# A change to a kernel

A Trainium2 kernel in Tile. Each change is traced through the code before it is run; then its result is given, and at the end why.

## The inputs

From the reference program:

~~~python
kernel_name = 'mk_sandwich_d1_jaxref_r4_72d827'
_drawn_inputs = setup_inputs
def setup_inputs(seed: int=0):
    np.random.seed(seed)
    _w = jnp.asarray
    def _L0_attn_setup():
        import jax, jax.numpy as jnp
        import numpy as np
        D_MODEL = 256
        NUM_HEADS = 16
        D_H = D_MODEL // NUM_HEADS
        BATCH, SEQ = (4, 512)
        key = jax.random.key(seed)
        kx, kq, kk, kv, ko = jax.random.split(key, 5)
        sigma = (2.0 / (D_MODEL + D_MODEL)) ** 0.5
        def trunc(k):
            return jax.random.truncated_normal(k, -3.0, 3.0, (D_MODEL, D_MODEL), dtype=jnp.float32) * sigma
        return {'x': jax.random.normal(kx, (BATCH, SEQ, D_MODEL), dtype=jnp.float32), 'Wq': trunc(kq), 'Wk': trunc(kk), 'Wv': trunc(kv), 'Wo': trunc(ko)}
    _L0_attn_in = _L0_attn_setup()
    def _L0_ffn_setup():
        import jax, jax.numpy as jnp
        import numpy as np
        ALPHA = 1.702
        LIMIT = 7.0
        TOP_K = 2
        key = jax.random.key(seed)
        ks = jax.random.split(key, 4)
        B, S, H, E, I = (2, 256, 256, 8, 512)
        return {'hidden_states': jax.random.normal(ks[0], (B, S, H), jnp.float32), 'router_weight': jax.random.normal(ks[1], (E, H), jnp.float32), 'router_bias': jnp.zeros((E,), jnp.float32), 'gate_up_proj': jax.random.normal(ks[2], (E, H, 2 * I), jnp.float32) * 0.02, 'gate_up_bias': jnp.zeros((E, 2 * I), jnp.float32), 'down_proj': jax.random.normal(ks[3], (E, I, H), jnp.float32) * 0.02, 'down_bias': jnp.zeros((E, H), jnp.float32)}
    _L0_ffn_in = _L0_ffn_setup()
    _d = {'L0_attn_x': _L0_attn_in['x'], 'L0_attn_Wq': _L0_attn_in['Wq'], 'L0_attn_Wk': _L0_attn_in['Wk'], 'L0_attn_Wv': _L0_attn_in['Wv'], 'L0_attn_Wo': _L0_attn_in['Wo'], 'L0_ffn_router_weight': _L0_ffn_in['router_weight'], 'L0_ffn_router_bias': _L0_ffn_in['router_bias'], 'L0_ffn_gate_up_proj': _L0_ffn_in['gate_up_proj'], 'L0_ffn_gate_up_bias': _L0_ffn_in['gate_up_bias'], 'L0_ffn_down_proj': _L0_ffn_in['down_proj'], 'L0_ffn_down_bias': _L0_ffn_in['down_bias']}
    _x0 = _d['L0_attn_x']
    _d['L0_attn_x'] = jax.random.normal(jax.random.fold_in(jax.random.key(seed), 1), (8, 1024, 256), dtype=_x0.dtype)
    del _x0
    return _d
def setup_inputs(seed=0):
    import zlib
    import numpy as np
    out = dict(_drawn_inputs(seed))
    spreads = {'L0_ffn_router_bias': (0.0, 0.486),
     'L0_ffn_gate_up_bias': (0.0, 0.1),
     'L0_ffn_down_bias': (0.0, 0.1)}
    factors = {}
    for name, (base, spread) in spreads.items():
        noise = np.random.default_rng([zlib.crc32(name.encode()), seed]).standard_normal(out[name].shape)
        drawn = base * np.exp(spread * noise) if base else spread * noise
        out[name] = jnp.asarray(drawn.astype(out[name].dtype))
    for name, factor in factors.items():
        out[name] = (out[name] * factor).astype(out[name].dtype)
    return out
~~~

## The kernel

This version passes the check below. Parts that the changes do not touch are left out, as marked.

~~~python
import itertools
from collections import deque
from contextlib import ExitStack
import concourse.bass as bass
import concourse.tile as tile
from concourse import mybir
from concourse.bass import ds, ts
from concourse.masks import make_identity
from concourse._compat import with_exitstack
F32 = mybir.dt.float32
AF = mybir.ActivationFunctionType
ALU = mybir.AluOpType
AX = mybir.AxisListType
PSUM = bass.MemoryType.PSUM
P = 128
# ... lines 16 to 19 left out
def piece(pe=0.0, dve=0.0, act=0.0, pool=0.0, after=0):
    return (pe, dve, act, pool), after
class Job:
    def __init__(self, gen, now):
        self.gen = gen
        self._next(now)
    def _next(self, now):
        got = next(self.gen, None)
        self.done = got is None
# ... lines 29 to 34 left out
    live = list(gens)
# ... lines 36 to 55 left out
):
    nc = tc.nc
    B, S, D = x.shape
    H = 16
    DH = D // H
    HS = 32
    HG = P // HS
    NG = H // HG
    VS = DH + 1
    KT = D // P
    NB = S // P
    QC = 512
    NC = S // QC
# ... lines 69 to 72 left out
    NT = B * S // TB
    NTB = TB // P
    I32 = mybir.dt.int32
    TOPK = 2
    TS = 256
    TN = TS // P
    R = B * S + TS
# ... lines 80 to 82 left out
    NTILES = FULL + HALVES
# ... lines 84 to 91 left out
    small = ctx.enter_context(tc.tile_pool(name="small", bufs=4))
# ... lines 93 to 120 left out
    before = const.tile([P, P], F32, name="before")
# ... lines 122 to 144 left out
    wT = {
# ... lines 146 to 150 left out
    slots = const.tile([P, NT, TOPK, NTB], I32, name="slots")
# ... lines 152 to 154 left out
    routed = []
# ... lines 156 to 177 left out
    def load_x(b):
        xt = x_buffer(f"x_{b}")[:, : NB * D].rearrange("p (n d) -> p n d", n=NB)
        for t in range(NB // NTB):
            nc.sync.dma_start(out=xt[:, ts(t, NTB), :], in_=x_t[b * (NB // NTB) + t])
        return xt
    xs = {0: load_x(0)}
# ... lines 184 to 203 left out
    def loaded(ap, most, engine=mybir.EngineType.SP):
# ... lines 205 to 208 left out
    def slot_rows(at, n=TN):
        return xs_dram[ds(at, n * P), :].rearrange("(n p) d -> p n d", p=P)
    def blocks(i):
        return TN if i < FULL else 1
    def fill_tails():
# ... lines 214 to 217 left out
        for e in range(E):
            at = loaded(itail[0:1, e : e + 1], E * R)
            apart(nc.sync.dma_start(out=slot_rows(at), in_=zeros), "xs")
    LATE = 4
# ... lines 222 to 231 left out
    def table(nr):
        yield piece(dve=0.8)
# ... lines 234 to 237 left out
        most = taken
# ... lines 239 to 242 left out
        else:
            spare = tp.tile([P, KT, QC], F32, tag="aT0", name=f"spare_{nr}")
            most = spare[:, 1, 5 * NTILES - E : 5 * NTILES]
# ... lines 246 to 259 left out
        yield piece(dve=0.6)
        nf = tp.tile([P, NT + 1, E], F32, tag="nf", name=f"nf_{nr}")
        nc.vector.tensor_copy(nf, ni)
        yield piece(dve=0.7)
        if not first_ones:
            over = spare[:, 0, : NT * E].rearrange("p (r e) -> p r e", e=E)
# ... lines 266 to 284 left out
        yield piece(pe=0.6, dve=0.2, after=3 if first_ones else 5)
        ps = bank([P, 3], F32, name=f"segps_{nr}")
# ... lines 287 to 295 left out
        yield piece(pe=0.3, dve=0.9, after=2)
        ps = bank([P, 3], F32, name=f"firstps_{nr}")
# ... lines 298 to 314 left out
        at = tp.tile([P, 1], F32, tag="at", name=f"at_{nr}")
# ... lines 316 to 320 left out
        yield piece(dve=1.0)
# ... lines 322 to 328 left out
        if not first_ones:
            yield piece(dve=0.9)
            nc.vector.tensor_tensor(alone[:, 1:2], at, ends[:, 1:2], ALU.add)
            left = spare[:, 1, :NTILES]
# ... lines 333 to 340 left out
        yield piece(pe=0.5, dve=0.6, after=2 if first_ones else 5)
        ps = bank([P, 2, NTILES], F32, name=f"tabps_{nr}")
# ... lines 343 to 353 left out
            some = tp.tile([P, 1], F32, tag="some", name=f"some_{nr}")
# ... lines 355 to 431 left out
        yield piece(dve=0.2)
# ... lines 433 to 436 left out
        yield piece(pool=1.1, after=1)
# ... lines 438 to 453 left out
    tp = ctx.enter_context(tc.tile_pool(name="tables", bufs=1))
    ap2 = ctx.enter_context(tc.tile_pool(name="attn2", bufs=2))
    ps_b = ctx.enter_context(tc.tile_pool(name="ps_b", bufs=3, space=PSUM))
# ... lines 457 to 461 left out
    with ExitStack() as attn:
        ap0 = attn.enter_context(tc.tile_pool(name="attn0", bufs=1))
# ... lines 464 to 470 left out
        uns, xnTs = {}, {}
# ... lines 472 to 478 left out
        def fill(i):
            in_order(nc.gpsimd.memset(qPs[i], 0.0))
            in_order(nc.gpsimd.memset(kPs[i], 1.0))
# ... lines 482 to 494 left out
        def begin():
# ... lines 496 to 513 left out
            xnTs[0] = ap0.tile([P, KT, S], F32, tag="xnT", name="xnT_0")
# ... lines 515 to 541 left out
            for name in ("q", "k"):
                uns[0, 0, name] = ap0.tile(
                    [P, S], F32, tag=f"un{name}", name=f"un{name}_0_0"
                )
            fill(0)
            got = all_of(steps[0])
            for kt in range(KT):
# ... lines 549 to 551 left out
            xn = apply(0, *got)
            got = all_of(steps[1])
            for kt in range(KT):
                weights("k", wr["k"], kt)
            for kt in range(KT):
                turn_x(0, 0, xn, kt)
            xn = apply(1, *got)
            for t in range(NC):
                if t:
                    for kt in range(KT):
# ... lines 562 to 564 left out
                spread(0, ts(t, QC))
            for mx in mxs:
                in_order(nc.gpsimd.memset(mx, NEG))
# ... lines 568 to 570 left out
            for i in range(1, NU):
                fill(i)
            return wr
        def others(wr):
# ... lines 575 to 582 left out
            for name in ("v", "o"):
                for kt in range(KT):
# ... lines 585 to 587 left out
            ps = bank([P, KT, E], F32, name="rps")
            for kt in range(KT):
                nc.tensor.transpose(ps[:, kt, :], rwr[:, ts(kt, P)], ident[:E, :E])
# ... lines 591 to 597 left out
            nc.sync.dma_start(
                out=bias_dram[:, :, : 2 * FT].rearrange("e p c -> p e c"), in_=bias
            )
            for e in range(E):
# ... lines 602 to 629 stand in the diff
                    vps[b % 2][:, ts(n2, 2), : H * VS].rearrange(
                        "p n (h c) -> p n h c", c=VS
                    )[:, :, :, :DH],
                    ps.rearrange("p n (h d) -> p n h d", d=DH),
                )
        def project_chunk(b, g2, name, c):
            ps = bank([P, QC], F32, name=f"pj{name}_{b}_{g2}_{c}")
            for kt in range(KT):
                nc.tensor.matmul(
                    ps, lhsT=wT[name][:, kt, ts(g2, P)], rhs=xnTs[b][:, kt, ts(c, QC)],
                    start=(kt == 0), stop=(kt == KT - 1),
                )
            nc.scalar.copy(uns[b, g2, name][:, ts(c, QC)], ps)
        def project(b, g2):
            for name in ("q", "k"):
                uns[b, g2, name] = ap0.tile(
# ... lines 646 to 652 stand in the diff
            row = qPs[u % NU].rearrange("(h r) (a n s) -> h r a n s", r=HS, n=TN, s=D)
            for a in range(S // (TN * D) if u >= NU else 0):
                nc.sync.dma_start(out=row[:, DH, a], in_=zeros[:HG, :, :D])
            for name, dsts in (("q", qPs), ("k", kPs)):
# ... lines 657 to 662 left out
        assert n == 4 and NC == 2
        WHOLE, EDGE, TWO = range(3)
        MAXIMA = [
            (TWO, [(1, 0, 2 * P), (5, 1, 2 * P)]), (EDGE, [(3, 0, QC)]), (EDGE, [(7, 1, QC)]),
            (WHOLE, [(4, 0, QC)]), (WHOLE, [(5, 0, QC)]), (TWO, [(0, 0, P), (2, 0, 3 * P)]),
            (TWO, [(4, 1, P), (6, 1, 3 * P)]), (WHOLE, [(6, 0, QC)]), (WHOLE, [(7, 0, QC)]),
        ]
        K = len(MAXIMA)
        LAG = K + 2
# ... lines 672 to 683 left out
        assert len(CELLS) == K and all(sum(w for *_, w in cells) == QC for cells in CELLS)
        ends_at = {max(k for k in range(K) if p in {c[0] for c in CELLS[k]}): p for p in range(len(PARTS))}
        def maxima_tiles(u):
            b, g = divmod(u, NG)
            qP, kP = qPs[u % NU], kPs[u % NU]
            mx = mxs[u % 2]
            edges = {}
            def rows():
                yield piece(dve=0.3)
                nc.vector.tensor_reduce(
                    nm.rearrange("p (h i) -> p h i", i=NB), mx, AX.X, ALU.max, negate=True,
# ... lines 695 to 697 left out
                for s in range(P // HS):
                    nc.vector.transpose(nmT[:, ts(s, HS)], nm[ts(s, HS), :])
                yield piece()
                for hh in range(HG):
                    nc.sync.dma_start(
# ... lines 703 to 705 left out
                        in_=nmT[ts(hh, NB), :],
                    )
            left = [K + NB // 2]
            def counted_off():
                left[0] -= 1
                if not left[0]:
                    rows_of[u] = start(urgent, rows())
            def pair_of_heads(k, pair):
                kind, tiles = MAXIMA[k]
                ps = ps_a.tile([P, 2, QC], F32, tag="a", name=f"sa_{u}_{k}_{pair}")
                blocks = ps.rearrange("p h (b k) -> p h b k", k=P)
                heads = ts(pair, 2)
                def score(hh, part):
                    i, c, w = tiles[part]
                    at = sum(t[2] for t in tiles[:part])
                    r = ds((2 * pair + hh) * HS, HS)
                    nc.tensor.matmul(
                        ps[:, hh, ds(at, w)], lhsT=qP[r, ts(i, P)], rhs=kP[r, ds(c * QC, w)],
                        start=True, stop=True,
                    )
                scores = [
                    (tiles[part][2], [
                        lambda hh=hh, part=part: score(hh, part) for hh in range(2)
                    ])
                    for part in range(len(tiles))
                ]
                def reduce():
                    i, c, w = tiles[0]
                    if kind == EDGE:
                        nc.vector.tensor_reduce(
                            mx[:, heads, i, 0:1], ps[:, :, : 3 * P], AX.X, ALU.max
                        )
                    elif kind == WHOLE:
                        nc.vector.tensor_reduce(mx[:, heads, i, 2:3], ps, AX.X, ALU.max)
                    elif w == P:
                        nc.vector.tensor_reduce(
                            mx[:, heads, tiles[1][0], 0:1], ps[:, :, P : 3 * P], AX.X, ALU.max
                        )
                    else:
                        nc.vector.tensor_reduce(
                            mx[:, heads, i : tiles[1][0] + 1 : n, 0], blocks[:, :, 0:4:2, :],
                            AX.X, ALU.max,
                        )
# ... lines 749 to 760 stand in the diff
                    edges[i] = ap2.tile([P, HG, 2, P], F32, tag="edge", name=f"edge_{u}_{i}")
                return edges[i]
            def masked_edges(i):
                d = edges.pop(i)
                yield piece(pool=1.25)
                in_order(nc.gpsimd.affine_select(
                    out=d, in_=d, compare_op=ALU.is_ge, fill=NEG,
# ... lines 768 to 778 stand in the diff
        def values_tiles(u):
            b, g = divmod(u, NG)
            qP, kP, vp = qPs[u % NU], kPs[u % NU], vps[b % 2]
            state = {}
            def pair_of_heads(k, pair, own):
# ... lines 784 to 786 left out
                if own:
                    both = ps_a.tile([P, 2, QC], F32, tag="a", name=f"sb_{u}_{k}_{pair}")
                    banks = [both[:, hh, :] for hh in range(2)]
                else:
                    banks = [
                        bank([P, QC], F32, name=f"sb_{u}_{k}_{2 * pair + hh}") for hh in range(2)
                    ]
                def score(hh, at, j, q0, w):
                    r = ds((2 * pair + hh) * HS, HS)
                    nc.tensor.matmul(
                        banks[hh][:, ds(at, w)], lhsT=kP[r, ts(j, P)], rhs=qP[r, ds(q0, w)],
                        start=True, stop=True,
                    )
                scores, at = [], 0
                for _, j, q0, w in CELLS[k]:
                    scores.append((w, [
                        lambda hh=hh, a=(at, j, q0, w): score(hh, *a) for hh in range(2)
                    ]))
                    at += w
                def exps():
                    if own:
                        nc.scalar.activation(pT[:, ts(pair, 2), :], both, AF.Exp)
                        return
                    for hh in range(2):
                        nc.scalar.activation(pT[:, 2 * pair + hh, :], banks[hh], AF.Exp)
                return scores, exps
            def masked(k):
                at = 0
                for _, j, q0, w in CELLS[k]:
                    if q0 == j * P:
                        d = state[k][:, :, ds(at, P)]
                        in_order(nc.gpsimd.affine_select(
                            out=d, in_=d, compare_op=ALU.is_ge, fill=0.0,
                            base=0, pattern=[[0, HG], [1, P]], channel_multiplier=-1,
                        ))
                    at += w
            def weighted(part):
                base, width = PARTS[part]
                cells = []
                for k in range(K):
                    at = 0
                    for of, j, q0, w in CELLS[k]:
                        if of == part:
                            cells.append((k, at, j, q0 - base, w))
                        at += w
                cells.sort(key=lambda cell: cell[2:])
                av = bank([P, width], F32, name=f"av_{u}_{part}")
                for nth, (k, at, j, q0, w) in enumerate(cells):
                    for hh in range(HG):
                        nc.tensor.matmul(
                            av[ds(hh * HS, HS), ds(q0, w)],
                            lhsT=vp[:, j, ds((g * HG + hh) * VS, HS)],
                            rhs=state[k][:, hh, ds(at, w)],
# ... lines 840 to 842 left out
                for k in list(state):
                    if k < last or last == K - 1:
                        del state[k]
                def turned():
                    if not part:
                        while divided and not divided[-1][0]:
                            emit(urgent, divided[-1][1])
                        avs_of[0] = ap2.tile([P, S], F32, tag="avs", name=f"avs_{u}", bufs=1)
                    nc.vector.transpose(avs_of[0][:, ds(base, width)], av)
                    credit[1] -= 0.2 + width / 960
                    if part == len(PARTS) - 1 or not part and g == NG - 1:
                        chunks = (0, 1) if g < NG - 1 else (min(part, 1),)
# ... lines 855 to 859 left out
        avs_of, divided, added = [None], [], set()
        aTs, finishes, turned_x = {}, [], set()
        def normalize(u, chunks, avs, mark):
# ... lines 863 to 872 left out
            rec = ap2.tile([P, NC, nb], F32, tag="rec", name=f"rec_{u}_{chunks[0]}", bufs=1)
# ... lines 874 to 878 left out
            if len(chunks) < NC:
                ph = ph.to_broadcast([P, NC, nb, DH])
            put = nc.gpsimd.tensor_tensor(
                pk.rearrange("p (s c d) -> p c s d", c=NC, d=DH), ph,
                rec.to_broadcast([P, NC, nb, DH]), ALU.mult,
# ... lines 884 to 886 left out
            yield piece(dve=0.65, after=3)
            avn = ap2.tile([P, QC], F32, tag="avn", name=f"avn_{u}_{chunks[0]}", bufs=1)
            nc.vector.transpose(avn, pk)
            yield piece(after=1)
# ... lines 891 to 896 left out
            if g == NG - 1:
                for c in chunks:
                    finishes.append(start(back, finish(b, c)))
        def finish(b, c):
            last = b == B - 1
            aT = aTs.pop((b, c))
            nth = b * NC + c
            while nth > 1 and nth - 2 not in turned_x:
                yield piece(after=1)
            copy = nc.vector.tensor_copy if last and c == 0 else nc.scalar.copy
            y = ap2.tile([P, NTB, D], F32, tag="y", name=f"y_{b}_{c}")
            for n2 in range(NTB // 2):
                yield piece(pe=1.75, act=0.6, after=0 if n2 else 2)
                ps = bank([P, 2, D], F32, name=f"yps_{b}_{c}_{n2}")
                for k in range(2):
                    for kt in range(KT):
                        nc.tensor.matmul(
                            ps[:, k, :], lhsT=aT[:, kt, ts(n2 * 2 + k, P)], rhs=wT["o"][:, kt, :],
                            start=(kt == 0), stop=(kt == KT - 1),
                        )
                copy(y[:, ts(n2, 2), :], ps)
            yield piece(after=1)
# ... lines 919 to 922 left out
            for n in range(NTB):
                add = (y[:, n, :], y[:, n, :], xs[b][:, c * NTB + n, :], ALU.add)
# ... lines 925 to 932 left out
            added.add(nth)
            yield piece(after=2)
            nc.sync.dma_start(out=x1_dram[b * NC + c], in_=y)
            while nth > 1 and not finishes[nth - 2].done:
                yield piece(after=1)
            yield from route(nth, y, last)
        def normed(dst, src):
            mv, rstd = yield from ln_steps(src, NTB)
            yield piece(dve=0.2, after=2)
# ... lines 942 to 946 left out
            for n in range(NTB):
                yield piece(act=0.55, after=0 if n else 1)
                nc.scalar.activation(
                    dst[:, n, :D], src[:, n, :], AF.Identity,
                    bias=shift[:, n : n + 1], scale=rstd[:, n : n + 1],
                )
            yield piece(after=1)
        def route(t, x1, last):
            xn = ap2.tile([P, NTB, XD], F32, tag="xn2", name=f"xn2_{t}")
            if t >= NT - TN - 1:
                yield from normed(xn, x1)
            else:
                mv, rstd = yield from ln_steps(x1, NTB)
                for n in range(NTB):
                    yield piece(pool=1.25)
                    ln_apply(xn[:, n, :D], x1[:, n, :], mv, rstd, n, nc.gpsimd)
            turned_x.add(t)
            more = 1 if last else 0
            xT = ap2.tile([P, KT, TB], F32, tag="xT", name=f"xT_{t}", bufs=1)
            for kt in range(KT):
                yield piece(pe=0.5, act=0.6, after=0 if kt else 2)
                ps = bank([P, NTB, P], F32, name=f"x2ps_{t}_{kt}")
                for n in range(NTB):
                    nc.tensor.transpose(ps[:, n, :], xn[:, n, ts(kt, P)], ident)
                nc.scalar.copy(xT[:, kt, :], ps.rearrange("p n c -> p (n c)"))
            yield piece(pe=0.6, act=0.3, after=1 + 2 * more)
            ps = bank([P, P], F32, name=f"lpsT_{t}")
            for kt in range(KT):
                for n in range(NTB):
                    nc.tensor.matmul(
                        ps[ds(n * HS, HS), :], lhsT=rw32[:, kt, :], rhs=xT[:, kt, ts(n, P)],
                        start=(kt == 0), stop=(kt == KT - 1),
                    )
            lgT = ap2.tile([P, P], F32, tag="lgT", name=f"lgT_{t}")
            nc.scalar.copy(lgT, ps)
            yield piece(pe=0.2, dve=0.2, after=1 + more)
            lps = bank([P, NTB, HS], F32, name=f"lps_{t}")
            nc.tensor.transpose(lps.rearrange("p n r -> p (n r)"), lgT, ident)
            lg = ap2.tile([P, NTB, E], F32, tag="lg", name=f"lg_{t}")
            nc.vector.tensor_tensor(lg, lps[:, :, :E], rbias, ALU.add)
            yield piece(dve=0.4)
            mx = small.tile([P, NTB], F32, tag="lmx", name="lmx")
            nc.vector.tensor_reduce(mx, lg, AX.X, ALU.max)
            nc.vector.tensor_tensor(
                lg, lg, mx.unsqueeze(2).to_broadcast([P, NTB, E]), ALU.subtract
            )
            yield piece(act=0.25, after=1)
# ... lines 994 to 997 left out
            yield piece(dve=0.6, after=1)
            sm = small.tile([P, NTB], F32, tag="lsm", name="lsm")
            nc.vector.tensor_reduce(sm, sc, AX.X, ALU.add)
            nc.vector.reciprocal(sm, sm)
            nc.vector.tensor_tensor(
                sc, sc, sm.unsqueeze(2).to_broadcast([P, NTB, E]), ALU.mult
            )
            rank = ap2.tile([P, NTB, E], F32, tag="rank", name=f"rank_{t}")
            s_j = sc.unsqueeze(2).to_broadcast([P, NTB, E, E])
            s_e = sc.unsqueeze(3).to_broadcast([P, NTB, E, E])
            gt = ap2.tile([P, NTB, E, E], F32, tag="gt", name=f"gt_{t}", bufs=1)
            ge = ap2.tile([P, NTB, E, E], F32, tag="ge", name=f"ge_{t}", bufs=1)
            yield piece(dve=0.85)
            nc.vector.tensor_tensor(gt, s_j, s_e, ALU.is_gt)
            nc.vector.tensor_tensor(ge, s_j, s_e, ALU.is_ge)
            for nth, (dst, with_it, op) in enumerate((
                (gt, upper, ALU.mult), (ge, lower, ALU.mult), (ge, gt, ALU.add),
            )):
                yield piece(pool=0.8, after=0 if nth else 1)
                in_order(nc.gpsimd.tensor_tensor(dst, dst, with_it, op))
            yield piece(dve=0.45, after=3)
            nc.vector.tensor_reduce(rank, ge, AX.X, ALU.add)
            yield piece(dve=0.5)
            is_r = ap2.tile([P, TOPK, NTB, E], F32, tag="is_r", name=f"is_r_{t}")
            chosen = ap2.tile([P, NTB, E], F32, tag="chosen", name=f"chosen_{t}")
            for r in range(TOPK):
                nc.vector.tensor_scalar(is_r[:, r], rank, float(r), None, ALU.is_equal)
            nc.vector.tensor_scalar(chosen, rank, float(TOPK), None, ALU.is_lt)
            yield piece(pe=0.6, dve=0.2, after=1 + 4 * more)
# ... lines 1027 to 1035 left out
            slot = ap2.tile([P, NTB, E], F32, tag="slot", name=f"slot_{t}")
            nc.vector.tensor_tensor(slot, counted[:, 0], region, ALU.add)
            nth = len(routed)
            routed.append(t)
            so_far = counts[:, nth, :]
            for n in range(NTB):
                nc.vector.tensor_tensor(slot[:, n, :], slot[:, n, :], so_far, ALU.add)
                after = counts[:, nth + 1, :]
                if n + 1 < NTB:
                    after = small.tile([P, E], F32, tag="after", name="after")
                nc.vector.tensor_tensor(after, so_far, counted[:, 1, n, :], ALU.add)
                so_far = after
            for of, dst in ((slot, slots), (sc, chosen_w)):
# ... lines 1049 to 1053 left out
                if dst is slots:
                    sf = ap2.tile([P, TOPK, NTB], F32, tag="sf", name=f"sf_{t}")
                    nc.vector.tensor_reduce(sf, pick, AX.X, ALU.add)
                    nc.vector.tensor_copy(slots[:, t], sf)
                else:
                    nc.vector.tensor_reduce(chosen_w[:, t], pick, AX.X, ALU.add)
# ... lines 1060 to 1065 left out
            nc.vector.tensor_reduce(xn[:, :, D + 1], first_of, AX.X, ALU.add)
            for r in range(TOPK):
                for n in range(NTB):
                    yield piece(pool=1.1, after=0 if last and (n or r) else 1)
# ... lines 1070 to 1075 left out
                    apart(put, "xs")
# ... lines 1077 to 1081 left out
        urgent, due, back = [], [], []
        rows_of = {}
        now = 0
        credit = [0.0] * 4
        def start(kind, gen):
            job = Job(gen, now)
            kind.append(job)
            return job
        def emit(kind, job):
# ... lines 1091 to 1137 stand in the diff
                    emit(kind, job)
        early = {}
        def load_early():
            flat = x_buffer("early")
            for i in range(IN_X):
                early[i] = flat[:, ts(i, XS)].rearrange("p (n d) -> p n d", n=TN)
                at = loaded(tables[NT - LATE][:, 1, i : i + 1], E * R)
                ahead_of(nc.sync.dma_start(out=early[i], in_=slot_rows(at)), "xs")
        engines = mybir.EngineType
        with tc.manual_schedule(
# ... lines 1148 to 1154 stand in the diff
                emit(due, more)
            jobs["v"] = start(due, values(0))
            UNITS = B * NG
            first, second = None, None
            behind, evacs = deque(), deque()
            def weights_due(s):
                while behind and behind[0][0] <= s:
                    _, of, part = behind.popleft()
# ... lines 1163 to 1170 stand in the diff
            for s in range(UNITS * K + LAG):
                u, k = divmod(s, K)
                u2, k2 = divmod(s - LAG, K)
                if k == 0:
                    first = maxima_tiles(u) if u < UNITS else None
                if k2 == 0:
                    second = values_tiles(u2) if u2 >= 0 else None
# ... lines 1178 to 1205 stand in the diff
                a = [first[0](k, pair) for pair in range(2)] if first else []
                v = [second[0](k2, pair, not first) for pair in (1, 0)] if second else []
                low = [*(a[0][0] if a else []), *(v[1][0] if v else [])]
                high = [*(v[0][0] if v else []), *(a[1][0] if a else [])]
                strips, at = [deque(high), deque(low)], [0, 0]
                while any(strips):
                    of = min((of for of in range(2) if strips[of]), key=lambda of: at[of])
                    columns, heads = strips[of].popleft()
# ... lines 1214 to 1232 stand in the diff
                        behind.append((s + 1, second, ends_at[k2]))
                if first:
                    first[1](k)
# ... lines 1236 to 1247 stand in the diff
                else:
# ... lines 1249 to 1254 stand in the diff
            weights_due(UNITS * K + LAG)
            evacuate()
            fourth.clear()
            free[0] = True
    def pool(name, bufs, **where):
        return ctx.enter_context(
            tc.tile_pool(name=name, bufs=bufs, reuse_waits="tile", **where)
# ... lines 1262 to 1269 left out
    def first_weights(i):
        tab = tables[NT - LATE if i < EARLY else NT]
        e = loaded(tab[:, 0, i : i + 1], E - 1)
        wg = m3.tile([P, KT, 2 * FF], F32, tag="wg", name=f"wg_{i}")
# ... lines 1274 to 1277 left out
    def load_tile(i):
        tab = tables[NT - LATE if i < EARLY else NT]
        xs_sb = early.pop(i, None)
        if xs_sb is None:
            at = loaded(tab[:, 1, i : i + 1], E * R)
            xs_sb = m4.tile([P, TN, XD], F32, tag="xs", name=f"xs_{i}")
            n = blocks(i)
            load = nc.sync.dma_start(out=xs_sb[:, :n, :], in_=slot_rows(at, n))
            if i < EARLY:
                ahead_of(load, "xs")
        if i not in begun:
            first_weights(i)
        e, wg = begun.pop(i)
# ... lines 1291 to 1300 left out
    def turned(i, xs_sb):
        ps = ps_x.tile([P, KT, TS], F32, tag="x", name=f"xtps_{i}")
        nb = blocks(i)
        for kt in range(KT):
            for n in range(nb):
                nc.tensor.transpose(ps[:, kt, ts(n, P)], xs_sb[:, n, ts(kt, P)], ident)
        xT = m2.tile([P, KT, TS], F32, tag="xsT", name=f"xsT_{i}")[:, :, : nb * P]
        nc.scalar.copy(xT, ps[:, :, : nb * P])
        far = m4.tile([P, TN], F32, tag="far", name=f"far_{i}")[:, :nb]
        xs_sb = xs_sb[:, :nb, :]
        nc.vector.tensor_scalar(
            far, xs_sb[:, :, D], float(B * S * TOPK), float(i * (TS + 1)), ALU.is_ge, ALU.mult
# ... lines 1313 to 1318 left out
        return xT
    def quarter(i, f, xT, wg, bs, act):
        w = blocks(i) * P
        ps = ps_gu.tile([P, 2, TS], F32, tag="gu", name=f"gu_{i}_{f}")
        for half in range(2):
            for kt in range(KT):
                nc.tensor.matmul(
                    ps[:, half, :w],
                    lhsT=wg[:, kt, ds(half * FF + f * P, P)],
                    rhs=xT[:, kt, :],
                    start=(kt == 0), stop=(kt == KT - 1),
                )
            if half == 0 and i + AHEAD < EARLY:
                pump(0.6, 0.0, 0.6, 0.35)
        gt = m3.tile([P, TS], F32, tag="gate", name=f"gate_{i}_{f}")[:, :w]
        nc.vector.tensor_scalar(gt, ps[:, 0, :w], bs[:, f : f + 1], LIMIT, ALU.add, ALU.min)
        sg = m3.tile([P, TS], F32, tag="sig", name=f"sig_{i}_{f}")[:, :w]
        nc.scalar.activation(sg, gt, AF.Sigmoid, scale=ALPHA)
# ... lines 1337 to 1385 left out
        def like(pool, tag, name, bufs=2):
# ... lines 1387 to 1401 left out
        of = results(t * TB * TOPK)
# ... lines 1403 to 1464 left out
    def tile_alone(i):
        xs_sb, wg, bs, wd = load_tile(i)
        xT = turned(i, xs_sb)
        act = m2.tile([P, FT, TS], F32, tag="act", name=f"act_{i}")
        last = None
        for f in range(FT):
            now = quarter(i, f, xT, wg, bs, act)
# ... lines 1472 to 1479 left out
    with tc.manual_schedule(engines={engines.PE, engines.DVE, engines.Activation}):
# ... lines 1481 to 1484 left out
        for i in range(IN_X, 2 * IN_X):
            at = loaded(tables[NT - LATE][:, 1, i : i + 1], E * R)
            early[i] = m4.tile([P, TN, XD], F32, tag="xs", name=f"xs_{i}")
            ahead_of(nc.sync.dma_start(out=early[i], in_=slot_rows(at)), "xs")
        xTs = {0: turned(0, loads[0][0])}
        behind, left = None, None
        waiting = deque()
        ready = 0
# ... lines 1493 to 1505 left out
        full = -1
        for nth, i in enumerate(order):
# ... lines 1508 to 1513 left out
            xT = xTs.pop(i)
            act = m2.tile([P, FT, TS], F32, tag="act", name=f"act_{i}")
            for f in range(FT):
# ... lines 1517 to 1519 left out
                left = now_left
# ... lines 1521 to 1545 left out
            ):
                waiting.append(ready)
                ready += 1
            if waiting and len(ends) < 2:
                work = both(waiting.popleft())
                next(work)
                wait = 2 if full < FULL - 3 else 1.5 if full < FULL - 1 else 1.625
                ends.append((full + wait, work))
# ... lines 1554 to 1557 left out
        while ends and ends[0][1] in stepped:
            an_end(NTILES)
        later = {*again, *waiting}
# ... lines 1561 to 1573 left out
        for r in [*waiting, *range(ready, NT)]:
# ... lines 1575 to 1583 left out
_OUTS = [((8, 1024, 256), "float32")]
def kernel(**inputs):
# ... lines 1586 to 1606 left out
    got = tuple(r.results[0][f"out_{i}_dram"] for i in range(len(_OUTS)))
    return got[0]
~~~

## The check

Each version is built for the chip and then run in the instruction-level simulator with its race detector on. The run must end, and the outputs must be finite and agree with the reference within bounds. A version can fail by a data race, a semaphore race, a deadlock, NaN or inf, wrong values, a read of memory that it has not written, or a refusal by the build. The simulator fills memory that was never written with NaN and refuses most reads of bytes that still belong to an earlier tile. Tile gives a tile its slot at its first write; tiles of one tag take their slots in the order in which the code first writes them, while other ready work may be reordered; a deadlock over slots is found when the kernel is built.

## Change 1, to the kernel above

~~~diff
--- before.py
+++ after.py
@@ -602,28 +602,35 @@
                 nc.sync.dma_start(
                     out=bias_dram[e, :, 2 * FT :], in_=down_b[e].partition_broadcast(P)
                 )
-        def prep(b):
+        def prep(b, until):
+            while b not in xs:
+                yield piece(after=1)
             xt = xs[b]
-            xnT = ap0.tile([P, KT, S], F32, tag="xnT", name=f"xnT_{b}")
-            xnTs[b] = xnT
             for t in range(NB // NTB):
                 mv, rstd = yield from ln_steps(xt[:, ts(t, NTB), :], NTB)
                 xn = ap3.tile([P, NTB, D], F32, tag="xn", name=f"xn_{b}_{t}")
                 for n in range(NTB):
                     yield piece(pool=1.25)
                     ln_apply(xn[:, n, :], xt[:, t * NTB + n, :], mv, rstd, n, nc.gpsimd)
+                while not until.done:
+                    yield piece(after=1)
+                if not t:
+                    xnTs[b] = xnT = ap0.tile([P, KT, S], F32, tag="xnT", name=f"xnT_{b}")
                 for kt in range(KT):
                     yield piece(pe=0.5, act=0.6, after=0 if kt else 2)
                     turn_x(b, t, xn, kt)
+                turned_xn[b] += 1
+        turned_xn = {0: NC}
         def values(b):
-            xnT = xnTs[b]
             for n2 in range(NB // 2):
+                while turned_xn[b] <= n2 * 2 // NTB:
+                    yield piece(after=1)
                 yield piece(pe=1.75, act=0.6, after=0 if n2 else 1)
                 ps = bank([P, 2, D], F32, name=f"vps_{b}_{n2}")
                 for k in range(2):
                     for kt in range(KT):
                         nc.tensor.matmul(
-                            ps[:, k, :], lhsT=xnT[:, kt, ts(2 * n2 + k, P)], rhs=wT["v"][:, kt, :],
+                            ps[:, k, :], lhsT=xnTs[b][:, kt, ts(2 * n2 + k, P)], rhs=wT["v"][:, kt, :],
                             start=(kt == 0), stop=(kt == KT - 1),
                         )
                 nc.scalar.copy(
@@ -646,7 +653,9 @@
                     [P, S], F32, tag=f"un{name}", name=f"un{name}_{b}_{g2}"
                 )
                 for c in range(NC):
-                    yield piece(pe=1.75, act=0.6, after=0 if c else 1)
+                    while turned_xn[b] <= c:
+                        yield piece(after=1)
+                    yield piece(pe=1.75, act=0.6)
                     project_chunk(b, g2, name, c)
         def spread(u, cols=slice(0, S)):
             b, g = divmod(u, NG)
@@ -749,12 +758,10 @@
                 def copies():
                     i, c, w = tiles[0]
                     if kind == EDGE:
-                        nc.scalar.copy(of_edge(i - 2)[:, heads, 1, :], blocks[:, :, 3, :])
-                    elif kind == TWO and w == P:
-                        nc.scalar.copy(of_edge(i)[:, heads], blocks[:, :, 0:4:3, :])
+                        nc.scalar.copy(of_edge(3)[:, heads, i // n, :], blocks[:, :, 3, :])
                     elif kind == TWO:
-                        for t, at in zip(tiles, (1, 3)):
-                            nc.scalar.copy(of_edge(t[0])[:, heads, 0, :], blocks[:, :, at, :])
+                        at = slice(0, 4, 3) if w == P else slice(1, 4, 2)
+                        nc.scalar.copy(of_edge(i)[:, heads], blocks[:, :, at, :])
                 return scores, reduce, copies
             def of_edge(i):
                 if i not in edges:
@@ -768,11 +775,12 @@
                     base=0, pattern=[[0, HG], [0, 2], [-1, P]], channel_multiplier=1,
                 ))
                 yield piece(dve=1.2, after=1)
-                nc.vector.tensor_reduce(mx[:, :, i : i + 3 : 2, 1], d, AX.X, ALU.max)
+                by = n if i % 2 else 2
+                nc.vector.tensor_reduce(mx[:, :, i : i + by + 1 : by, 1], d, AX.X, ALU.max)
                 counted_off()
             def done(k):
                 kind, tiles = MAXIMA[k]
-                for i in {1: [1], 2: [5], 5: [0], 6: [4]}.get(k, []):
+                for i in {0: [1], 2: [3], 5: [0], 6: [4]}.get(k, []):
                     start(urgent, masked_edges(i))
                 counted_off()
             return pair_of_heads, done
@@ -1091,47 +1099,58 @@
             job.run(now)
             if job.done:
                 kind.remove(job)
-        def candidates():
-            for kind in (urgent, due[:1], back):
+        def candidates(large=False):
+            later = large and ("p1" not in jobs or jobs["p1"].done)
+            for kind in (urgent, back, due[:3]) if later else (urgent, due[:3], back):
                 for job in list(kind):
                     yield (due if kind is not urgent and kind is not back else kind), job
         def earn(*us):
             for i, more in enumerate(us):
                 credit[i] = min(credit[i] + more, 1.3 if i in (0, 3) else 0.9)
-        def affordable(least, most):
-            for kind, job in candidates():
-                if job.ready <= now and least <= job.cost[0] <= most and all(
-                    not cost or has >= 0 or (kind is urgent and not i)
+        def affordable(least, most, short, over):
+            for kind, job in candidates(least >= 1.0):
+                if job.ready <= now and least <= job.cost[0] <= most and job.cost[1] <= short and all(
+                    not cost or has >= 0 or (kind is urgent and not i) or (over and not i % 2)
                     for i, (cost, has) in enumerate(zip(job.cost, credit))
                 ):
                     return kind, job
-        def spend(least=0.0, most=9.0):
-            found = affordable(least, most)
+        def spend(least=0.0, most=9.0, short=9.0, over=False):
+            found = affordable(least, most, short, over)
             if found:
                 kind, job = found
                 found = job.cost
+                import sys as _s
+                if job.cost[0]: _s.stderr.write(f"   PE {job.cost[0]} {'urg' if kind is urgent else 'due' if kind is due else 'back'} {job.gen.__qualname__.split('.')[-1]}\n")
                 for i, cost in enumerate(job.cost):
                     credit[i] -= cost
                 emit(kind, job)
             return found
-        def pump(*us, most=9.0, big=False):
+        def fill(most=0.0, short=9.0):
             nonlocal now
+            while spend(most=most, short=short):
+                pass
+            now += 1
+        def pump(*us):
             earn(*us)
-            if most <= 1.0:
-                spend(least=0.1, most=most)
-                if big:
-                    spend(least=1.0)
-                most = min(most, 0.0)
-            while True:
-                got = spend(most=most)
-                if not got:
-                    break
-                if got[0] >= 0.3 and most <= 1.0:
-                    most = min(most, 0.29)
-            now += 1
-        def finish_by(*jobs):
-            while not all(job.done for job in jobs):
-                emit(due, due[0])
+            fill(most=9.0)
+        large, jobs, xs_wanted = [0.0], {}, [1]
+        def load_next_x():
+            b = xs_wanted[0]
+            if b < B and b not in xs and (b < 3 or (b - 3) * NC + 1 in added):
+                xs[b] = load_x(b)
+        def finish_by(*names):
+            for name in names:
+                while not jobs[name].done:
+                    import sys as _s
+                    _s.stderr.write(f"FORCED {name}\n")
+                    first = jobs.get("x") if name in ("p0", "v") else None
+                    if not first or first.done:
+                        emit(due, jobs[name])
+                    elif xs_wanted[0] in xs:
+                        emit(due, first)
+                    else:
+                        emit(back, back[0])
+                        load_next_x()
         def finish_all():
             while urgent or due or back:
                 for kind, job in candidates():
@@ -1148,7 +1167,6 @@
             engines={engines.PE, engines.DVE, engines.Activation, engines.SP}
         ):
             free[0] = False
-            jobs = {}
             wr = begin()
             more = start(due, others(wr))
             for _ in range(2 * KT):
@@ -1163,8 +1181,6 @@
                     turned, (_, columns) = of[2](part)
                     evacs.append(turned)
                     credit[0] -= 0.1 + columns / 600
-            def free_x(b):
-                return b < 2 or (b - 2) * NC + 1 in added
             def evacuate():
                 while evacs:
                     evacs.popleft()()
@@ -1178,28 +1194,28 @@
                 if first:
                     b, g = divmod(u, NG)
                     if k == 4 and g == 1:
-                        finish_by(jobs["v"], jobs["p1"])
+                        finish_by("v", "p1")
                     if k == (4 if g == 1 else 2) and g < NG - 1:
                         spread(u + 1)
-                    if k == 2 and g == 1 and b + 1 < B:
-                        while not free_x(b):
-                            emit(back, back[0])
-                        if b + 1 not in xs:
-                            xs[b + 1] = load_x(b + 1)
-                        jobs["x"] = start(due, prep(b + 1))
+                    if k == 0 and g == 1 and b + 1 < B:
+                        turned_xn[b + 1] = 0
+                        jobs["x"] = start(due, prep(b + 1, jobs["p1"]))
+                    if k == 4 and g == 1 and b + 1 < B:
+                        jobs["v"] = start(due, values(b + 1))
                     if k == 4 and g == 0:
                         jobs["p1"] = start(due, project(b, 1))
                     if k == 4 and g == 2 and b + 1 < B:
                         jobs["p0"] = start(due, project(b + 1, 0))
-                    if b + 1 < B and b + 1 not in xs and (g or k > 4) and free_x(b):
-                        xs[b + 1] = load_x(b + 1)
-                    if k == K - 4 and g == NG - 1 and b + 1 < B:
-                        jobs["v"] = start(due, values(b + 1))
+                        due.insert(0, due.pop())
+                    xs_wanted[0] = b + 1
+                    if g or k > 4:
+                        load_next_x()
                     if k == K - 2 and g == NG - 1 and b + 1 < B:
-                        finish_by(jobs["p0"])
+                        finish_by("p0")
                         spread(u + 1)
                 if second and k2 == 0:
                     while not rows_of[u2].done:
+                        _s.stderr.write(f"FORCED rows\n")
                         emit(urgent, rows_of[u2])
                 if u == UNITS - 1 and not early and NT - LATE in known:
                     load_early()
@@ -1214,19 +1230,22 @@
                     at[of] += columns
                     for score in heads:
                         score()
-                us, room = 2.0, 0.8
+                us, rate = 2.0, 0.9
+                import sys as _s
+                _s.stderr.write(f"STEP {s} u {u} k {k} routed {len(routed)} turned {len(turned_x)} due {len(due)} back {len(back)} urg {len(urgent)} credit {[round(c,1) for c in credit]} large {round(large[0],2)} due0 {due[0].gen.__qualname__.split(chr(46))[-1] if due else None}\n")
                 kind = MAXIMA[k][0] if first else WHOLE
                 of_dve = {WHOLE: 1.22, EDGE: 0.98, TWO: 0.72}[kind]
                 of_act = 1.2 + {WHOLE: 0.0, EDGE: 0.36, TWO: 0.65}[kind]
                 evacuate()
+                if a and v:
+                    earn(0.0, us - of_dve, us - of_act, us - 0.35)
+                    fill(short=0.7)
                 for pair in range(2):
                     if v:
                         v[pair][1]()
                     if a:
                         a[pair][1]()
                         a[pair][2]()
-                    if not pair and a and v:
-                        pump(0.0, us - of_dve, us - of_act, us - 0.35, most=0.0)
                 if second:
                     second[1](k2)
                     if k2 in ends_at:
@@ -1236,12 +1255,20 @@
                 weighing = bool(behind) and behind[0][0] <= s
                 weights_due(s)
                 if a and v:
-                    credit[0] += room
-                    pump(
-                        2 * us - 2.07, us - of_dve, us - of_act, us - 0.35, most=0.6,
-                        big=not weighing,
-                    )
-                    credit[0] -= room
+                    earn(0.0, us - of_dve, us - of_act, us - 0.35)
+                    large[0] = min(large[0] + (0.0 if weighing else rate), 1.5)
+                    if not weighing and large[0] >= 0.5 and spend(1.0, over=True):
+                        large[0] -= 1
+                        weighing = True
+                    left = full = 0.6 if weighing else 0.9
+                    while True:
+                        got = spend(0.1, left, over=True)
+                        if not got:
+                            break
+                        left -= got[0]
+                    if not weighing and left > full - 0.4 and large[0] > -1 and spend(1.0, over=True):
+                        large[0] -= 1
+                    fill()
                 elif a:
                     pump(1.6, 1.2, 1.2, 1.6)
                     pump(0.0, 1.2, 1.2, 1.6)
@@ -1249,6 +1276,7 @@
                     pump(1.2, 2.0, 0.8, 1.4)
                 if s == UNITS * K + 3 and not early:
                     while NT - LATE not in known:
+                        _s.stderr.write(f"FLUSH {s}\n")
                         emit(back, back[0])
                     load_early()
             evacuate()
~~~

### Trace

1. The hunks, in order.
- `prep(b, until)`: waits for `xs[b]`, allocates the `xnT` tile (ap0) late, counts `turned_xn`.
- `values` and `project`: wait on `turned_xn` and read `xnTs[b]` late.
- `copies`, `masked_edges`, `done`: the tag `edge` pairs tiles (1,5), (3,7), (0,2), (4,6); `mx` strides change.
- Scheduler: `candidates`, `affordable`, `spend` get new arguments and stderr writes; a new `def fill(most=0.0, short=9.0)`; `pump` shrinks; `large`, `jobs`, `xs_wanted`, `load_next_x`, and `finish_by` by names.
- Main loop: start points of x and v move; the pumping is rewritten; stderr lines are added.

2. Edges. `MAXIMA[0]` is `(TWO, [(1, 0, 2 * P), (5, 1, 2 * P)])`. Tile 1 fills blocks 0..1 and tile 5 fills blocks 2..3. Query tile 1's diagonal is key block 1, at position 1; tile 5's is key block 5, which is chunk 1's block 1, at position 3. `slice(1, 4, 2)` gives 1 and 3. Entry 5 is `(0,0,P),(2,0,3*P)`: diagonals at 0 and 3, which `slice(0, 4, 3)` gives. EDGE tiles 3 and 7 have block 3 and go to `of_edge(3)[:, heads, i // n, :]`, with 3//4=0 and 7//4=1. Shapes agree on each copy.

3. Maxima columns. `by = n if i % 2 else 2` gives 1:6:4 = {1,5}, 3:8:4 = {3,7}, 0:3:2 = {0,2} and 4:7:2 = {4,6}. All eight column-1 entries are written. `done` starts edge 1 at k=0, 3 at k=2, 0 at k=5 and 4 at k=6, each after its last copy. The count is 9 + 4 = 13, equal to `K + NB // 2` = 9+4. With bufs=2 on `edge`, the live tiles at k=1..2 are edge 1 and edge 3. This closes.

4. `xnT` life. Does batch 1's `xnT` get allocated while `project(0, 1)` still has reads to issue? `while not until.done` precedes the `ap0.tile` call, and `until` is `jobs["p1"]`, the last projection of batch b. But `values(b)` reads `xnTs[b]` too. v(b) is started at g==1, k==4 of the batch before and is forced by `finish_by("v", "p1")` at g==1, k==4. If x started turning before v ended, the old tile would have unissued reads. For batch 0, v starts in the prologue with four pieces, and the steps before LAG=11 call `pump(1.6, ...)` with `most=9.0`, so four pieces of 1.75 have room by s=13. It depends on credit, so it is possible trouble, not certain.

5. `finish_by("v", "p1")`. With "v" unfinished and x unfinished, `emit(due, first)` is taken whenever `xs_wanted[0] in xs`. x may sit at `while not until.done` on p1, which this loop never advances. That would loop for ever in Python, but only if v(b) is unfinished at that point. By the reasoning of step 4 it has probably ended. Not certain.

6. Names. `_s` in the main loop is bound by `import sys as _s` at s=0. Its first earlier-in-text use, `FORCED rows`, needs `second and k2 == 0`, so s >= 11. It is bound by then. `__qualname__` exists on generators. `jobs` is now bound before the `with`, and `candidates` reads `jobs["p1"]` only after its membership test.

7. The name `fill`. The passing code has, at eight spaces inside `with ExitStack() as attn:`,
`def fill(i):` with `memset(qPs[i], 0.0)` and `memset(kPs[i], 1.0)`.
The change adds, at the same indentation and in the same function,
`def fill(most=0.0, short=9.0):`. A `with` opens no scope in Python, and no enclosing `def` separates the two places: `begin`, `route` and `urgent, due, back = [], [], []` all stand at the same eight spaces. Does the second `def` rebind the first? It does.

8. Who calls it, and when? `begin()` contains `fill(0)` and `for i in range(1, NU): fill(i)`. These are closure lookups made at call time. The call `wr = begin()` stands inside `with tc.manual_schedule(...)`, after both definitions, so `fill(0)` runs the scheduler's loop with `most=0`.

9. Does that call raise? `spend(most=0, short=9.0)` calls `affordable(0.0, 0, 9.0, False)`, then `candidates(False)`. `urgent`, `due` and `back` are empty, since `more = start(due, others(wr))` comes after `begin()`. It returns None, `now` grows by one, and nothing is emitted. The build goes on without any memset of `qPs` and `kPs`.

10. Does another printed write cover the same bytes? A head owns HS=32 partitions and DH=16 hold q or k. The printed DMA in `spread`, `out=row[:, DH, a]`, writes row 16 of q only, and only for `u >= NU`. `rows()` sends `nmT` by DMA; its destination is left out, and `in_=nmT[ts(hh, NB), :]` is a source of 8 partitions by 128, 1024 values, one row of S per head. The copies in `spread` are left out, but their sources `un*` hold DH rows a head packed in 128 partitions (HG=4 pairs with P/HS, NG=4). The 0.0 and 1.0 constants of the padding have no other printed writer.

11. Who reads them? `score` takes `r = ds((2 * pair + hh) * HS, HS)`, all 32 rows, for `lhsT=qP[r, ts(i, P)]` and `rhs=kP[r, ...]`. The contraction covers rows 16..31, so the first maxima matmul at s=0 multiplies unwritten rows of both operands. Never-written memory is NaN. The Trainium skill's page on TensorE says the matmul computes `lhsT.T @ rhs`, a sum over the partitions, so one NaN row poisons every output.

12. Could the NaN be hidden? The scores go to `tensor_reduce` max, to `nm`, and into the exponentials. No printed select replaces all of them; `affine_select` touches only diagonal blocks. So the fault meets every schedule at the first unit.

13. Weighing. Steps 4 and 5 are possible schedule troubles; steps 7 to 11 are certain. The padding memsets vanish because `fill` is rebound, and the first score matmul reads never-written partitions. The cause is an unwritten read, and those bytes are NaN-filled; the forecast is that it shows as NaN on the way, with the report of an unwritten read as the near alternative.

Verdict before the run: it produces NaN or inf (chance of passing: 3 in 100).

### Result

The version deadlocked.

~~~text
DeadlockException: Deadlock detected!
Tile ge_5_9602 (needed by I-9649, InstTensorTensor from kernel.py::1020) is waiting for a slot of tag 'ge' of pool 'attn2' (bufs=1); all of that tag's slots are held by ge_4_9099.
Tile yps_3_1_0_9692 (needed by I-9693, InstMatmult from kernel.py::921) is waiting for a slot of tag 'b' of pool 'ps_b' (bufs=3); all of that tag's slots are held by av_16_0_9617, sb_16_4_0_9657, sb_16_4_1_9658.
If the tiles on a line above must be live at the same time, raise bufs= for their tag or give some of them another tag.
  line 1632, in kernel: with _tile.TileContext(nc) as tc:
~~~

## Trying a fix

`ge` has one slot. The DVE write of `ge_5` (I-9649) waits for `ge_4`, whose last printed reader is route 4's `tensor_reduce(rank, ge, ...)`. `gt_5` got its single slot, so route 4's third Pool piece had been issued; its reduce, `after=3`, was likely still unready when the rewritten pumping let route 5 overtake. The second line follows: at s=159 the transpose of `av_16_0` queues behind I-9649 on DVE; the `sb_16_4` exponentials follow an ACT copy that waits for a DVE maximum; PE stops at `yps_3_1_0`. `finishes[nth - 2]` keeps two routes apart, not neighbours. A repair can order single-slot neighbours; `xT` has the same gap. A gate needs no space, unlike `bufs=2`. Step 7's rebound `fill` is separate and real; the scheduler's gets another name.

~~~diff
--- before.py
+++ after.py
@@ -868,4 +868,5 @@
         avs_of, divided, added = [None], [], set()
         aTs, finishes, turned_x = {}, [], set()
+        xT_read, ge_read = set(), set()
         def normalize(u, chunks, avs, mark):
             b, g = divmod(u, NG)
@@ -971,4 +972,6 @@
             turned_x.add(t)
             more = 1 if last else 0
+            while t and t - 1 not in xT_read:
+                yield piece(after=1)
             xT = ap2.tile([P, KT, TB], F32, tag="xT", name=f"xT_{t}", bufs=1)
             for kt in range(KT):
@@ -986,4 +989,5 @@
                         start=(kt == 0), stop=(kt == KT - 1),
                     )
+            xT_read.add(t)
             lgT = ap2.tile([P, P], F32, tag="lgT", name=f"lgT_{t}")
             nc.scalar.copy(lgT, ps)
@@ -1016,4 +1020,6 @@
             gt = ap2.tile([P, NTB, E, E], F32, tag="gt", name=f"gt_{t}", bufs=1)
             ge = ap2.tile([P, NTB, E, E], F32, tag="ge", name=f"ge_{t}", bufs=1)
+            while t and t - 1 not in ge_read:
+                yield piece(after=1)
             yield piece(dve=0.85)
             nc.vector.tensor_tensor(gt, s_j, s_e, ALU.is_gt)
@@ -1026,4 +1032,5 @@
             yield piece(dve=0.45, after=3)
             nc.vector.tensor_reduce(rank, ge, AX.X, ALU.add)
+            ge_read.add(t)
             yield piece(dve=0.5)
             is_r = ap2.tile([P, TOPK, NTB, E], F32, tag="is_r", name=f"is_r_{t}")
@@ -1126,5 +1133,5 @@
                 emit(kind, job)
             return found
-        def fill(most=0.0, short=9.0):
+        def spend_all(most=0.0, short=9.0):
             nonlocal now
             while spend(most=most, short=short):
@@ -1133,5 +1140,5 @@
         def pump(*us):
             earn(*us)
-            fill(most=9.0)
+            spend_all(most=9.0)
         large, jobs, xs_wanted = [0.0], {}, [1]
         def load_next_x():
@@ -1240,5 +1247,5 @@
                 if a and v:
                     earn(0.0, us - of_dve, us - of_act, us - 0.35)
-                    fill(short=0.7)
+                    spend_all(short=0.7)
                 for pair in range(2):
                     if v:
@@ -1269,5 +1276,5 @@
                     if not weighing and left > full - 0.4 and large[0] > -1 and spend(1.0, over=True):
                         large[0] -= 1
-                    fill()
+                    spend_all()
                 elif a:
                     pump(1.6, 1.2, 1.2, 1.6)
~~~

Route t now issues its first writes of `xT`, `gt` and `ge` only after the printed last reads by route t-1, so none can stand ahead of its slot's release. A route waits only for an earlier one, so the gates close no circle. The rename gives `begin` its memsets back, without which the score matmuls would read never-written rows. The risk left is shifted timing at other single-slot tags, `avn`, `rec` or `xnT`, whose guards are partly left out. A pass is more likely than not. Chance of passing: 69 in 100.

The patched version passed the check.

The run confirms that the deadlock is gone for the check; the patched version was not run on a chip. The gates cure the order of routes and give up only a head start of route t into tiles with one slot. The `xT` gate and the rename were not tested alone, so the forecast's NaN is unproven. The lines of `Job` that apply `after` are left out and no order of emission is printed, so how route 5 came to overtake route 4 is inferred. `rec` and `avn`, also `bufs=1`, deserve a look; part of `normalize` is left out.

## Why change 1 failed

The deciding rule comes from how Tile gives out slots: with one slot for a tag, no use of one tile may stand, in any engine's order, behind the first write of the next tile or behind work that waits for that write. Under `manual_schedule` that order is, for the engines it names, the order in which the jobs emit. Before the change only the old pacing kept neighbouring routes apart; no printed wait did.

The second fault is one of names: a later `def` in the same function rebinds the earlier one for every closure that looks it up at call time. The old code had only one `fill` in that scope.

On a chip. The build stops while the instructions are being ordered, so no program exists and nothing reaches a chip.

On a chip. The build stops while the instructions are being ordered, so no program exists and nothing reaches a chip.

The trace in hindsight. No step traced the body of `route`; step 7 names it only for its indentation. Step 1 listed the new `candidates`, `affordable` and `spend`, and later steps looked at the scheduler only for `v`'s credit, `finish_by`, names and the call with empty lists in step 9, never for the order in which two `route` jobs now emit. A change of pacing should have sent the trace to the single-slot tags of jobs that can overlap.

Step 13 and the verdict forecast NaN, which only running shows; the build stopped first on a deadlock that no step had found. Its "steps 7 to 11 are certain", and step 12's "meets every schedule", presumed a program. Steps 7 to 9 read a real defect: the second `def fill` rebinds the memset helper. The deadlock came first, so NaN from it was not seen. The patched version renames the new function to `spend_all` and does not have the defect. Steps 4 and 5 worried about `xnT` and a Python loop. The patch leaves that code alone, and the message names neither.

To carry over. When a change alters which generator job is emitted next, check for each tag filled by jobs that can overlap that no use of the tile whose slot a first write needs stands behind that write, or behind work that waits for it. With `bufs=1` that is the tile just before. A wait in the code keeps this order under any pacing.
